# A change to a kernel

A Trainium2 kernel in Tile for eight cores. Each change is traced through the code before it is run; then its result is given, and at the end why.

## The inputs

From the reference program:

~~~python
kernel_name = 'mk_prb_d1_jaxref_r4_90f3e0'
~~~

The reference program's inputs, by name, type and shape, before any split over the cores:

~~~text
L0_attn_x: bfloat16 [2, 2048, 256]
L0_attn_cpe1_w: bfloat16 [256, 1, 3]
L0_attn_cpe1_b: bfloat16 [256]
L0_attn_norm1_g: bfloat16 [256]
L0_attn_norm1_b: bfloat16 [256]
L0_attn_in_w: bfloat16 [256, 256]
L0_attn_in_b: bfloat16 [256]
L0_attn_actp_w: bfloat16 [256, 256]
L0_attn_actp_b: bfloat16 [256]
L0_attn_dwc_w: bfloat16 [256, 1, 3]
L0_attn_dwc_b: bfloat16 [256]
L0_attn_qk_w: bfloat16 [256, 512]
L0_attn_qk_b: bfloat16 [512]
L0_attn_lepe_w: bfloat16 [256, 1, 3]
L0_attn_lepe_b: bfloat16 [256]
L0_attn_out_w: bfloat16 [256, 256]
L0_attn_out_b: bfloat16 [256]
L0_attn_cpe2_w: bfloat16 [256, 1, 3]
L0_attn_cpe2_b: bfloat16 [256]
L0_attn_norm2_g: bfloat16 [256]
L0_attn_norm2_b: bfloat16 [256]
L0_attn_fc1_w: bfloat16 [256, 1024]
L0_attn_fc1_b: bfloat16 [1024]
L0_attn_fc2_w: bfloat16 [1024, 256]
L0_attn_fc2_b: bfloat16 [256]
L0_ffn_w1_w: bfloat16 [1024, 256]
L0_ffn_w1_s: bfloat16 [1024]
L0_ffn_w2_w: bfloat16 [1024, 256]
L0_ffn_w2_s: bfloat16 [1024]
L0_ffn_h1_w: bfloat16 [1024, 1024]
L0_ffn_h1_s: bfloat16 [1024]
L0_ffn_h2_w: bfloat16 [1024, 1024]
L0_ffn_h2_s: bfloat16 [1024]
L0_ffn_w3_w: bfloat16 [256, 1024]
L0_ffn_w3_s: bfloat16 [256]
~~~

## The kernel

This version passes the check below.

~~~python
from contextlib import ExitStack
import numpy as np
import ml_dtypes
import concourse.bass as bass
from concourse import mybir
ALL = ("core_a", "core_b", "hbm")
A = "L0_attn_"
F = "L0_ffn_"
BF = mybir.dt.bfloat16
FP = mybir.dt.float32
ACT = mybir.ActivationFunctionType
OP = mybir.AluOpType
GROUPS = [list(range(8))]
N = 512
E = N + 8
SEQ = 2048
C = 256
def input_shard_spec():
    return {
        F + "w1_w": (ALL, None),
        F + "w2_w": (ALL, None),
        F + "h1_w": (ALL, None),
        F + "h2_w": (ALL, None),
        F + "w3_w": (None, ALL),
    }
def _masks():
    t = np.zeros((8, 128, 10), np.float32)
    for r in range(8):
        t[r, :, 0] = float(r % 4 != 0)
        t[r, :, 1] = float(r % 4 != 3)
        for s in range(8):
            t[r, :, 2 + s] = float(s // 4 == r // 4)
    return t
def _blocks():
    return np.kron(np.eye(8), np.ones((16, 16))).astype(ml_dtypes.bfloat16)
def kernel(tc, ins, outs):
    nc = tc.nc
    V, S, P, T = nc.vector, nc.scalar, nc.gpsimd, nc.tensor
    out = outs[0]
    mask_t = nc.inline_tensor(_masks(), name="edge_masks")
    ident_t = nc.inline_tensor(np.eye(128).astype(ml_dtypes.bfloat16), name="ident_mat")
    block_t = nc.inline_tensor(_blocks(), name="block_mats")
    ET = mybir.EngineType
    with ExitStack() as es:
        cp = es.enter_context(tc.sbuf_pool(name="cp", bufs=1))
        sp = es.enter_context(tc.sbuf_pool(name="sp", bufs=2))
        pf = es.enter_context(tc.psum_pool(name="pf", bufs=3))
        ps1 = es.enter_context(tc.psum_pool(name="ps1", bufs=1))
        pa = es.enter_context(tc.psum_pool(name="pa", bufs=2))
        def sb(name, shape, dt=BF):
            return cp.tile(shape, dt, name=name)
        def psf(name="f"):
            return pf.tile([128, 512], FP, name=name, tag="f")
        def pst(name="ft"):
            return pf.tile([128, 1024], BF, name=name, tag="f")
        def pss(name="s", dt=FP):
            return ps1.tile([128, 512 if dt == FP else 1024], dt, name=name, tag="s")
        def psa(name="a"):
            return pa.tile([128, 2, 512], FP, name=name, tag="a")
        es.enter_context(tc.manual_schedule(engines={ET.PE, ET.Activation, ET.DVE, ET.Pool, ET.SP}))
        pid = nc.sync.partition_id()
        dz = sb("dz", [128, 512])
        V.memset(dz[:], 0.0)
        ident_s = sb("ident_s", [128, 128])
        ident = ident_s[:]
        nc.scalar.dma_start(out=ident, in_=ident_t[:, :])
        wn = sb("wn", [128, 2, C])
        nc.scalar.dma_start(out=wn[:, 0], in_=ins[F + "w1_w"][:, :])
        nc.scalar.dma_start(out=wn[:, 1], in_=ins[F + "w2_w"][:, :])
        nc.scalar.preload_act_table_set("sqrt_and_others")
        h1n = sb("h1n", [128, 1024])
        nc.scalar.dma_start(out=h1n[:], in_=ins[F + "h1_w"][:, :])
        xflat = ins[A + "x"][:, :, :].rearrange("b l c -> (b l) c")
        x_sb = sb("x_sb", [128, 4, C])
        for h in range(2):
            nc.sync.dma_start(
                out=x_sb[:, 2 * h:2 * h + 2],
                in_=xflat[bass.ds(pid * N + h * 256, 256), :].rearrange("(t p) c -> p t c", p=128),
            )
        xh = sb("xh", [8, C])
        h2n = sb("h2n", [128, 1024])
        nc.sync.dma_start(out=h2n[:], in_=ins[F + "h2_w"][:, :])
        nc.sync.dma_start(out=xh[0:4, :], in_=xflat[bass.ds((pid * N + N) % 4096, 4), :])
        nc.sync.dma_start(out=xh[4:8, :], in_=xflat[bass.ds((pid * N + 4092) % 4096, 4), :])
        msk = sb("msk", [128, 10], FP)
        nc.sync.dma_start(out=msk[:], in_=mask_t[bass.ds(pid, 1), :, :].rearrange("o p k -> (o p) k"))
        cols = {}
        class Vecs:
            def __init__(self, tag, vecs, convs):
                self.tag = tag
                self.nr = sum(n for _, n, _ in vecs)
                self.ncv = 2 * len(convs)
                self.rows = sb("rows" + tag, [self.nr, 128])
                self.crows = sb("crows" + tag, [self.ncv, 384])
                self.ncol = self.nr + 3 * self.ncv
                self.vb = sb("vb" + tag, [128, self.ncol])
                self.vf = sb("vf" + tag, [128, self.ncol], FP)
                for j, (nme, eng) in enumerate(convs):
                    eng.dma_start(
                        out=self.crows[2 * j:2 * j + 2, :],
                        in_=ins[nme][:, :, :].rearrange("(t p) o k -> t (p o k)", t=2),
                    )
                    for c in range(2):
                        for k in range(3):
                            cols[(nme, 3 * c + k)] = (self, self.nr + k * self.ncv + 2 * j + c)
                pos = 0
                for nme, n, eng in vecs:
                    eng.dma_start(out=self.rows[pos:pos + n, :], in_=ins[nme][:].rearrange("(t p) -> t p", p=128))
                    for k in range(n):
                        cols[(nme, k)] = (self, pos + k)
                    pos += n
            def turn(self, copy):
                ps = pss("vt" + self.tag, BF)
                T.transpose(ps[:, 0:self.nr], self.rows[:], ident[0:self.nr, 0:self.nr])
                cv = self.crows[:].rearrange("r (n k) -> r k n", k=3)
                for k in range(3):
                    o = self.nr + k * self.ncv
                    T.transpose(ps[:, o:o + self.ncv], cv[:, k], ident[0:self.ncv, 0:self.ncv])
                copy(self.vf[:], ps[:, 0:self.ncol])
            def narrow(self, copy):
                copy(self.vb[:], self.vf[:])
        def vec(nme, k, n=1, b=False):
            g, c0 = cols[(nme, k)]
            return (g.vb if b else g.vf)[:, c0:c0 + n]
        SY, SC, PO = nc.sync, nc.scalar, nc.gpsimd
        early = Vecs(
            "E",
            [(F + "w1_s", 8, PO), (F + "w2_s", 8, PO), (A + "cpe1_b", 2, PO)],
            [(A + "cpe1_w", PO)],
        )
        we = [sb(f"we{j}", [128, 8, 256]) for j in range(2)]
        h1e = sb("h1e", [128, 8, 1024])
        h2e = sb("h2e", [128, 8, 1280])
        kve = sb("kve", [128, 8, 34], FP)
        oe = [sb(f"oe{t}", [128, 8, C if t < 3 else 128]) for t in range(5)]
        cc = es.enter_context(
            tc.collective(
                replica_groups=GROUPS,
                shared_outs=[we[0][:], we[1][:], h1e[:], h2e[:], kve[:]] + [o[:] for o in oe],
                sems=10,
            )
        )
        mid = Vecs(
            "M",
            [(A + "norm1_g", 2, PO), (A + "norm1_b", 2, PO), (A + "in_b", 2, SY), (A + "actp_b", 2, SY),
             (A + "dwc_b", 2, SY), (F + "w3_s", 2, SY)],
            [(A + "dwc_w", PO)],
        )
        w3n = sb("w3n", [128, 2, 128])
        def wload(nme, n_o):
            rows = ins[A + nme].shape[0] // 128
            t = sb(nme, [128, rows, n_o])
            nc.sync.dma_start(out=t[:], in_=ins[A + nme][:, :].rearrange("(t p) o -> p t o", p=128))
            return t
        late = Vecs(
            "L",
            [(F + "h1_s", 8, SY), (A + "qk_b", 4, SY), (A + "lepe_b", 2, SY), (F + "h2_s", 8, SY),
             (A + "out_b", 2, SY), (A + "cpe2_b", 2, SY), (A + "norm2_g", 2, SY), (A + "norm2_b", 2, SY),
             (A + "fc1_b", 8, SY)],
            [(A + "lepe_w", SY), (A + "cpe2_w", SY)],
        )
        inw = wload("in_w", 256)
        nc.sync.dma_start(out=w3n[:], in_=ins[F + "w3_w"][:, :].rearrange("(t p) i -> p t i", p=128))
        actw = wload("actp_w", 256)
        qkw = wload("qk_w", 512)
        kb2 = sb("kb2", [2, 256])
        V.memset(kb2[:], 1.0)
        nc.sync.dma_start(out=kb2[0:1, :], in_=ins[A + "qk_b"][256:512].rearrange("(o n) -> o n", o=1))
        bh = sb("bh", [128, 128])
        nc.sync.dma_start(out=bh[:], in_=block_t[:, :])
        blk = bh[:]
        outw = wload("out_w", 256)
        fb2 = sb("fb2", [128, C])
        nc.sync.dma_start(out=fb2[:], in_=ins[A + "fc2_b"][:].partition_broadcast(128))
        fc1w = wload("fc1_w", 1024)
        fc2w = wload("fc2_w", 256)
        eps = sb("eps", [128, 1], FP)
        V.memset(eps[:], 1e-5)
        avgm = sb("avgm", [128, 128])
        V.memset(avgm[:], 1.0 / 256)
        avg = sb("avg", [128, 1])
        V.memset(avg[:], 1.0 / 256)
        half = sb("half", [128, 6], FP)
        V.memset(half[:], -0.5)
        ones2 = sb("ones2", [2, 128])
        V.memset(ones2[:], 1.0)
        neg1 = sb("neg1", [128, 1], FP)
        V.memset(neg1[:], -1.0)
        zeps = sb("zeps", [128, 1], FP)
        V.memset(zeps[:], 1e-6 * SEQ)
        mv = sb("mv", [128, 5, 2], FP)
        V.memset(mv[:], 1.0)
        vT = sb("vT", [128, 4, 2, 129])
        V.memset(vT[:, :, :, 128:129], 1.0)
        def gather(dst, src, k):
            inc = cc.remote_dma_broadcast_einops(dst[:], src, remote_sem=cc.sems[k], repeat="R p f -> S p R f")
            cc.wait_inc(cc.sems[k], inc, acquire=[dst[:]])
        def spin(n):
            p = pss("spin")
            for _ in range(n):
                T.matmul(p[:], dz[:, 0:128], dz[:], start=True, stop=True)
        spin(5)
        wm = sb("wm", [128, 512])
        ps = pst()
        for j in range(2):
            for ic in range(2):
                T.transpose(ps[:, (j * 2 + ic) * 128:(j * 2 + ic + 1) * 128], wn[:, j, ic * 128:(ic + 1) * 128], ident)
        S.copy(wm[:], ps[:, 0:512])
        gather(we[0], wm[:, 0:256], 0)
        gather(we[1], wm[:, 256:512], 8)
        spin(3)
        xn = sb("xn", [128, 4, C])
        xnh = sb("xnh", [8, C])
        xT2 = sb("xT2", [128, 2, E])
        xT = [xT2[:, c] for c in range(2)]
        st = sb("st", [128, 5, 6], FP)
        rs = sb("rs", [128, 5], FP)
        srcs = [(x_sb[:, t], xn[:, t], 128) for t in range(4)] + [(xh[:], xnh[:], 8)]
        def stats(t):
            src, dst, np_ = srcs[t]
            V.bn_stats(st[0:np_, t], src)
        def aggr(t):
            V.bn_aggr(mv[0:srcs[t][2], t], st[0:srcs[t][2], t])
        for lo in (0, 2):
            stats(lo)
            stats(lo + 1)
            aggr(lo)
            aggr(lo + 1)
            S.activation(rs[:, lo:lo + 2], mv[:, lo:lo + 2, 1], ACT.Sqrt, bias=eps[:])
        h1m = sb("h1m", [128, 1024])
        h2m = sb("h2m", [128, 1280])
        ph1, ph2 = pst("ph1"), pst("ph2")
        def turn8(p, w):
            for ic in range(8):
                T.transpose(p[:, ic * 128:(ic + 1) * 128], w[:, ic * 128:(ic + 1) * 128], ident)
        def norm0(t):
            src, dst, np_ = srcs[t]
            V.tensor_scalar(dst, src, mv[0:np_, t, 0:1], rs[0:np_, t:t + 1], OP.subtract, OP.mult)
        pxt = [pst("pxt0"), pa.tile([128, 2048], BF, name="pxt1", tag="a")]
        def turnx(t):
            for c in range(2):
                T.transpose(pxt[c][:, t * 128:(t + 1) * 128], xn[:, t, c * 128:(c + 1) * 128], ident)
        V.reciprocal(rs[:, 0:2], rs[:, 0:2])
        norm0(0)
        norm0(1)
        turn8(ph1, h1n)
        S.preload_act_table_set("silu_and_others")
        S.copy(h1m[:], ph1[:])
        gather(h1e, h1m[:], 1)
        turnx(0)
        turnx(1)
        V.reciprocal(rs[:, 2:4], rs[:, 2:4])
        norm0(2)
        norm0(3)
        stats(4)
        turnx(2)
        turnx(3)
        for c in range(2):
            V.tensor_copy(xT[c][:, 4:516], pxt[c][:, 0:512])
        turn8(ph2, h2n)
        S.copy(h2m[:, 0:1024], ph2[:])
        aggr(4)
        early.turn(V.tensor_copy)
        rh = sb("rh", [8, 1], FP)
        V.tensor_scalar(rh[:], mv[0:8, 4, 1:2], 1e-5, None, OP.add)
        P.tensor_tensor(rs[0:8, 4:5], rh[:], half[0:8, 0:1], OP.pow)
        def conv_mid(dst, src, c, nme, lo, hi, mid):
            V.tensor_scalar(dst[:, lo:hi], src[:, lo:hi], mid, vec(A + nme + "_b", c), OP.mult, OP.add)
        def conv_tap(dst, src, c, nme, lo, hi, k):
            V.scalar_tensor_tensor(
                dst[:, lo:hi], src[:, lo - 1 + k:hi - 1 + k], vec(A + nme + "_w", 3 * c + k), dst[:, lo:hi],
                OP.mult, OP.add)
        def conv(dst, src, nme, lo, hi, mid):
            for c in range(2):
                conv_mid(dst[c], src[c], c, nme, lo, hi, mid(c))
            for k in (0, 2):
                for c in range(2):
                    conv_tap(dst[c], src[c], c, nme, lo, hi, k)
        def plus1(nme):
            w = sb(nme + "p", [128, 2], FP)
            V.tensor_scalar(w[:], vec(A + nme, 1, 2), 1.0, None, OP.add)
            return w
        def halves(lo, hi):
            m = (hi - lo) // 2
            return [(0, lo, m), (1, lo + m, m)]
        def groups(lo, hi):
            m = (hi - lo) // 2
            n = -(-m // 3)
            n += (m - n) % 2
            return n, [(h, l + o, o) for h, l, _ in halves(lo, hi) for o in (0, n - n % 2, m - n)]
        def v2(ap, lo, hi):
            return ap[:, lo:hi].rearrange("p (h m) -> p h m", h=2)
        class Norm:
            def __init__(self, dst, src, lo, hi, g):
                self.dst, self.src, self.lo, self.hi, self.g = dst, src, lo, hi, g
                self.m = (hi - lo) // 2
                self.n, self.gs = groups(lo, hi)
                self.xcs, self.sqs = [], []
            def mean(self):
                self.p = psa("mean")
                for h, l, n in halves(self.lo, self.hi):
                    for c in range(2):
                        T.matmul(self.p[:, h, 0:n], avgm[:], self.src[c][:, l:l + n], start=c == 0, stop=c == 1)
            def center(self, o):
                xc = sp.tile([128, 2, self.m], BF, name=f"xc{o}")
                V.tensor_tensor(xc[:], v2(self.src[o], self.lo, self.hi), self.p[:, :, 0:self.m], OP.subtract)
                self.xcs.append(xc)
            def square(self, o):
                sq = sp.tile([128, 2, self.m], BF, name=f"sq{o}")
                if o == 0:
                    S.activation(sq[:], self.xcs[0][:], ACT.Square)
                else:
                    V.tensor_tensor(sq[:], self.xcs[1][:], self.xcs[1][:], OP.mult)
                self.sqs.append(sq)
            def rstd(self):
                vps = pss("vps")
                n = self.n
                for k, (h, l, o) in enumerate(self.gs):
                    for c in range(2):
                        T.matmul(vps[0:n, k:k + 1], self.sqs[c][:, h, o:o + n], avg[:], start=c == 0, stop=c == 1)
                rv = sp.tile([128, 6], FP, name="rv")
                self.r = sp.tile([128, 6], BF, name="rstd")
                V.tensor_scalar(rv[0:n], vps[0:n, 0:6], 1e-5, None, OP.add)
                P.tensor_tensor(self.r[0:n], rv[0:n], half[0:n], OP.pow)
            def spread(self):
                n = self.n
                self.rb = rb = psa("rb")
                for k, (h, l, o) in enumerate(self.gs):
                    T.matmul(rb[:, h, o:o + n], self.r[0:n, k:k + 1].broadcast_to([n, 128]), ident[0:n, 0:n],
                             start=True, stop=True)
            def scale(self, c):
                V.scalar_tensor_tensor(v2(self.dst[c], self.lo, self.hi), self.xcs[c][:], vec(A + self.g, c),
                                       self.rb[:, :, 0:self.m], OP.mult, OP.mult)
        def mm(src, w, o0, lo, hi):
            p = psa()
            for h, l, n in halves(lo, hi):
                for c in range(2):
                    T.matmul(p[:, h, 0:n], w[:, c, o0:o0 + 128], src[c][:, l:l + n], start=c == 0, stop=c == 1)
            return p[:, :, 0:(hi - lo) // 2]
        def edges(eng, t, lo):
            k = 516 - lo
            e = t[:, lo:lo + 2 * k].rearrange("p (e k) -> p e k", e=2)[:, :, 0:4 - lo]
            eng.tensor_tensor(e, e, msk[:, 0:2].unsqueeze(2).broadcast_to([128, 2, 4 - lo]), OP.mult)
        def fold(name, ws, no, nb, biases):
            ps = pss("fold")
            t = sb(name, [128, no * len(ws)], FP)
            for k, w in enumerate(ws):
                for o in range(no):
                    for c in range(2):
                        T.matmul(ps[:, k * no + o:k * no + o + 1], w[:, c, o * 128:(o + 1) * 128],
                                 vec(A + nb, c, b=True), start=c == 0, stop=c == 1)
            for k, bias in enumerate(biases):
                V.tensor_tensor(t[:, k * no:(k + 1) * no], ps[:, k * no:(k + 1) * no], vec(A + bias, 0, no), OP.add)
            return t
        w3s = sb("w3s", [128, 2, 128])
        hh = [sb(f"hh{o}", [128, N]) for o in range(8)]
        g1 = [sb(f"g1_{o}", [128, N]) for o in range(8)]
        g2 = [sb(f"g2_{o}", [128, N]) for o in range(8)]
        gm = [sb(f"gm{o}", [128, N]) for o in range(8)]
        held = {}
        def f1m(o, wide=False):
            if wide:
                p = psa()
                pu, pv = p[:, 0], p[:, 1]
            else:
                pu, pv = psf()[:], psf()[:]
            held[o] = pu, pv
            f1h(o, 0)
            f1h(o, 1)
        def f1h(o, j):
            for c in range(2):
                T.matmul(held[o][j], we[j][:, o, c * 128:(c + 1) * 128], xT[c][:, 4:4 + N], start=c == 0, stop=c == 1)
        us = {}
        def f1u(o):
            us[o] = sp.tile([128, N], BF, name="u", bufs=3)
            S.activation(us[o][:], held[o][0], ACT.Silu, scale=vec(F + "w1_s", o))
        def f1p(o, on_pool=False):
            if o not in us:
                f1u(o)
            u, pv = us[o], held.pop(o)[1]
            if on_pool:
                w = sp.tile([128, N], BF, name="pvs", bufs=3)
                S.activation(w[:], pv, ACT.Copy, scale=vec(F + "w2_s", o))
                P.tensor_tensor(hh[o][:], u[:], w[:], OP.mult)
            else:
                V.scalar_tensor_tensor(hh[o][:], pv, vec(F + "w2_s", o), u[:], OP.mult, OP.mult)
        def hm(dst, src, w, s, o, ts=slice(0, N), p=None, some=range(8)):
            n = ts.stop - ts.start
            if some[0] == 0:
                p = psf() if p is None else p
                held[(s, o)] = dst[o][:, ts], p[:, 0:n], vec(F + s, o)
            for i in some:
                T.matmul(held[(s, o)][1], w[:, o, i * 128:(i + 1) * 128], src[i][:, ts], start=i == 0, stop=i == 7)
        def hp(s, o):
            dst, p, sc = held.pop((s, o))
            S.activation(dst, p, ACT.Gelu, scale=sc)
        def f2m(o, p=None, some=range(8)):
            hm(g1, hh, h1e, "h1_s", o, p=p, some=some)
        def f2p(o):
            hp("h1_s", o)
        def f2(o):
            f2m(o)
            f2p(o)
        parts = [slice(0, 256), slice(256, 384), slice(384, 512)]
        def f3(hf, o):
            hm(g2, g1, h2e, "h2_s", o, parts[hf])
            hp("h2_s", o)
        x1 = [sb(f"x1_{c}", [128, E]) for c in range(2)]
        xn2 = [sb(f"xn2_{c}", [128, E]) for c in range(2)]
        xi = [sb(f"xi{c}", [128, 1032]) for c in range(2)]
        xc = [sb(f"xc{c}", [128, E]) for c in range(2)]
        v = [sb(f"v{c}", [128, 1032]) for c in range(2)]
        ar = [sb(f"ar{c}", [128, E]) for c in range(2)]
        q = [sb(f"q{c}", [128, E]) for c in range(2)]
        le = [sb(f"le{c}", [128, E]) for c in range(2)]
        ao = [sb(f"ao{c}", [128, E]) for c in range(2)]
        x2p = [sb(f"x2p{c}", [128, 1032]) for c in range(2)]
        x2 = [sb(f"x2_{c}", [128, E]) for c in range(2)]
        xn3 = [sb(f"xn3_{c}", [128, E]) for c in range(2)]
        pu01, pv01 = psa("pu01"), psa("pv01")
        for o in range(2):
            held[o] = pu01[:, o], pv01[:, o]
            f1h(o, 0)
        cpe1p = plus1("cpe1_w")
        norm0(4)
        f1h(0, 1)
        phx = pss("phx", BF)
        for c in range(2):
            T.transpose(phx[:, c * 8:c * 8 + 8], xnh[:, c * 128:(c + 1) * 128], ident[0:8, 0:8])
        f1h(1, 1)
        phv = phx[:, 0:16].rearrange("p (c k) -> p c k", c=2)
        V.tensor_scalar(xT2[:, :, 0:4], phv[:, :, 4:8], msk[:, 0:1], None, OP.mult)
        V.tensor_scalar(xT2[:, :, 516:520], phv[:, :, 0:4], msk[:, 1:2], None, OP.mult)
        conv(x1, xT, "cpe1", 1, 519, lambda c: cpe1p[:, c:c + 1])
        f1u(0)
        f1u(1)
        f1p(0, True)
        f1p(1, True)
        f1m(2)
        f1p(2, True)
        f1m(3, True)
        f1p(3, True)
        f1m(4)
        mid.turn(V.tensor_copy)
        norm1 = Norm(xn2, x1, 1, 519, "norm1_g")
        norm1.mean()
        f1u(4)
        norm1.center(0)
        norm1.center(1)
        norm1.square(0)
        norm1.square(1)
        mid.narrow(V.tensor_copy)
        f1m(5, True)
        f1u(5)
        held[6] = psf()[:], psf()[:]
        f1h(6, 0)
        norm1.rstd()
        f1h(6, 1)
        f1p(4)
        f1p(5, True)
        f1p(6, True)
        iab = fold("iab", [inw, actw], 2, "norm1_b", ["in_b", "actp_b"])
        inb, actb = iab[:, 0:2], iab[:, 2:4]
        f1m(7)
        f1u(7)
        norm1.spread()
        norm1.scale(0)
        norm1.scale(1)
        f1p(7)
        for oc in range(2):
            P.tensor_scalar(w3s[:, oc], w3n[:, oc], vec(F + "w3_s", oc), None, OP.mult)
        late.turn(V.tensor_copy)
        late.narrow(V.tensor_copy)
        f2m(0, some=range(0, 5))
        for o in range(2):
            p = mm(xn2, inw, o * 128, 1, 519)
            S.activation(v2(xi[o], 1, 519), p, ACT.Identity, bias=inb[:, o:o + 1])
            edges(V, xi[o], 1)
            conv_mid(xc[o], xi[o], o, "dwc", 2, 518, vec(A + "dwc_w", 3 * o + 1))
            if o == 0:
                conv_tap(xc[0], xi[0], 0, "dwc", 2, 518, 0)
        conv_tap(xc[0], xi[0], 0, "dwc", 2, 518, 2)
        conv_tap(xc[1], xi[1], 1, "dwc", 2, 518, 0)
        conv_tap(xc[1], xi[1], 1, "dwc", 2, 518, 2)
        pw3 = pss("pw3", BF)
        for oc in range(2):
            T.transpose(pw3[:, oc * 128:(oc + 1) * 128], w3s[:, oc], ident)
        V.tensor_copy(h2m[:, 1024:1280], pw3[:, 0:256])
        gather(h2e, h2m[:], 2)
        f2m(0, some=range(5, 8))
        pr = [mm(xn2, actw, o * 128, 3, 517) for o in range(2)]
        for o in range(2):
            S.activation(v2(ar[o], 3, 517), pr[o], ACT.Silu, bias=actb[:, o:o + 1])
            S.activation(v[o][:, 2:518], xc[o][:, 2:518], ACT.Silu)
            P.tensor_scalar(v[o][:, 2:4], v[o][:, 2:4], msk[:, 0:1], None, OP.mult)
            P.tensor_scalar(v[o][:, 516:518], v[o][:, 516:518], msk[:, 1:2], None, OP.mult)
        f2m(1)
        pvt = pss("pvt", BF)
        def turnv(c):
            for t in range(4):
                k0 = (t * 2 + c) * 128
                T.transpose(pvt[:, k0:k0 + 128], v[c][:, 4 + t * 128:4 + (t + 1) * 128], ident)
        turnv(0)
        f2m(2, some=range(0, 4))
        turnv(1)
        V.tensor_copy(vT[:, :, :, 0:128], pvt[:].rearrange("p (t c n) -> p t c n", t=4, c=2))
        kT = sb("kT", [128, 4, 256])
        kps = [psa("kp")[:, 0], pss("kp")[:]]
        ek = sb("ek", [128, 2, 512])
        for t2 in range(2):
            for t in range(2):
                o = kps[t2][:, t * 256:(t + 1) * 256]
                tok = 4 + (2 * t2 + t) * 128
                T.matmul(o, ones2[:], kb2[:], start=True, stop=False)
                for c in range(2):
                    T.matmul(o, v[c][:, tok:tok + 128], qkw[:, c, 256:512], start=False, stop=c == 1)
            S.activation(ek[:, t2], kps[t2], ACT.Exp, bias=neg1[:])
            V.scalar_tensor_tensor(kT[:, 2 * t2:2 * t2 + 2].rearrange("p t n -> p (t n)"), ek[:, t2], 1.0, kps[t2],
                                   OP.min, OP.max)
        f2m(2, some=range(4, 8))
        qb1 = sb("qb1", [128, 2], FP)
        V.tensor_scalar(qb1[:], vec(A + "qk_b", 0, 2), 1.0, None, OP.add)
        def q_mm(o):
            p = mm(v, qkw, o * 128, 3, 517)
            e = sp.tile([128, 514], BF, name="eq")
            ev = e[:].rearrange("p (h m) -> p h m", h=2)
            S.activation(ev, p, ACT.Exp, bias=vec(A + "qk_b", o))
            return o, p, e, ev
        def q_max(o, p, e, ev):
            V.tensor_scalar(e[:], e[:], 1.0, None, OP.min)
            V.scalar_tensor_tensor(v2(q[o], 3, 517), p, qb1[:, o:o + 1], ev, OP.add, OP.max)
        q0 = q_mm(0)
        wide = psa("f2w")
        f2m(3, wide[:, 0])
        q_max(*q0)
        q1 = q_mm(1)
        kvp = pss("kvp")
        for c in range(2):
            for t in range(4):
                T.matmul(kvp[:, c * 129:(c + 1) * 129], kT[:, t, c * 128:(c + 1) * 128], vT[:, t, c],
                         start=t == 0, stop=t == 3)
        kvx = sb("kvx", [128, 2, 128], FP)
        kvm = sb("kvm", [128, 34], FP)
        for c in range(2):
            V.tensor_tensor(kvx[:, c], kvp[:, c * 129:c * 129 + 128], blk, OP.mult)
            V.tensor_reduce(kvm[:, c * 16:(c + 1) * 16], kvx[:, c].rearrange("p (h e) -> p e h", e=16),
                            mybir.AxisListType.X, OP.add)
            V.tensor_copy(kvm[:, 32 + c:33 + c], kvp[:, c * 129 + 128:c * 129 + 129])
        gather(kve, kvm[:], 3)
        q_max(*q1)
        f2m(4, wide[:, 1])
        f2p(0)
        f2p(1)
        f2p(2)
        cpe2p = plus1("cpe2_w")
        xr = sb("xr", [128, 4, C])
        for t in range(4):
            P.tensor_tensor(xr[:, t], x_sb[:, t], fb2[:], OP.add)
        f2p(3)
        f2p(4)
        kvw = sb("kvw", [128, 8, 34], FP)
        kvs = sb("kvs", [128, 34], FP)
        V.tensor_tensor(kvw[:], kve[:], msk[:, 2:10].unsqueeze(2).broadcast_to([128, 8, 34]), OP.mult)
        V.tensor_reduce(kvs[:], kvw[:].rearrange("p r f -> p f r"), mybir.AxisListType.X, OP.add)
        kvd = sb("kvd", [128, 2, 128])
        ksd = sb("ksd", [128, 2, 128])
        for c in range(2):
            V.tensor_scalar(ksd[:, c], blk, kvs[:, 32 + c:33 + c], None, OP.mult)
        zs = []
        lns = []
        S.preload_act_table_set("natural_log_exp_and_others")
        for c in range(2):
            den = psa("den")
            for h, l, m in halves(3, 517):
                T.matmul(den[:, h, 0:m], ksd[:, c], q[c][:, l:l + m], start=True, stop=True)
            ln = sp.tile([128, 2, 257], FP, name="ln")
            S.activation(ln[:], den[:, :, 0:257], ACT.Ln, bias=zeps[:])
            lns.append(ln)
        for c in range(2):
            z = sp.tile([128, 2, 257], BF, name="z")
            S.activation(z[:], lns[c][:], ACT.Exp, scale=-1.0)
            zs.append(z)
        for c in range(2):
            V.tensor_tensor(kvd[:, c].rearrange("p (h e) -> p h e", e=16),
                            kvs[:, c * 16:(c + 1) * 16].unsqueeze(1).broadcast_to([128, 8, 16]),
                            blk.rearrange("p (h e) -> p h e", e=16), OP.mult)
        conv(le, v, "lepe", 3, 517, lambda c: vec(A + "lepe_w", 3 * c + 1))
        f2m(5)
        for c in range(2):
            pn = psa("pn")
            for h, l, m in halves(3, 517):
                T.matmul(pn[:, h, 0:m], kvd[:, c], q[c][:, l:l + m], start=True, stop=True)
            V.tensor_tensor(v2(ao[c], 3, 517), pn[:, :, 0:257], zs[c][:], OP.mult)
            V.tensor_tensor(ao[c][:, 3:517], ao[c][:, 3:517], le[c][:, 3:517], OP.add)
            V.tensor_tensor(ao[c][:, 3:517], ao[c][:, 3:517], ar[c][:, 3:517], OP.mult)
        f2m(6)
        f2p(5)
        f2p(6)
        f2(7)
        for o in range(2):
            p = mm(ao, outw, o * 128, 3, 517)
            V.scalar_tensor_tensor(v2(x2p[o], 3, 517), p, vec(A + "out_b", o), v2(x1[o], 3, 517), OP.add, OP.add)
            edges(P, x2p[o], 3)
        conv(x2, x2p, "cpe2", 4, 516, lambda c: cpe2p[:, c:c + 1])
        fc1b = fold("fc1b", [fc1w], 8, "norm2_b", ["fc1_b"])
        for o in range(0, 5):
            f3(0, o)
        norm2 = Norm(xn3, x2, 4, 516, "norm2_g")
        norm2.mean()
        norm2.center(0)
        norm2.center(1)
        norm2.square(0)
        norm2.square(1)
        f3(0, 5)
        f3(0, 6)
        norm2.rstd()
        f3(0, 7)
        f3(1, 0)
        f3(1, 1)
        norm2.spread()
        norm2.scale(0)
        norm2.scale(1)
        for o in range(2, 6):
            f3(1, o)
        om = sb("om", [128, 4, C])
        oflat = out[:, :, :].rearrange("b l c -> (b l) c").rearrange("(r t p) c -> t p r c", r=8, t=4)
        def fc1(o):
            p = psf()
            for c in range(2):
                T.matmul(p[:], fc1w[:, c, o * 128:(o + 1) * 128], xn3[c][:, 4:4 + N], start=c == 0, stop=c == 1)
            S.activation(gm[o][:], p[:], ACT.Gelu, bias=fc1b[:, o:o + 1])
        def last(t, lo, hi, k, sem):
            p = psf()
            tt = slice(t * 128, (t + 1) * 128)
            n = hi - lo
            for i in range(8):
                T.matmul(p[:, 0:n], g2[i][:, tt], h2e[:, i, 1024 + lo:1024 + hi], start=i == 0, stop=False)
            for c in range(lo // 128, hi // 128):
                o = c * 128 - lo
                T.matmul(p[:, o:o + 128], x2[c][:, 4 + t * 128:4 + (t + 1) * 128], ident, start=False, stop=False)
            for i in range(8):
                T.matmul(p[:, 0:n], gm[i][:, tt], fc2w[:, i, lo:hi], start=False, stop=i == 7)
            V.tensor_tensor(om[:, t, lo:hi], p[:, 0:n], xr[:, t, lo:hi], OP.add)
            gather(oe[k], om[:, t, lo:hi], sem)
            nc.sync.dma_start(out=oflat[t][:, :, lo:hi], in_=oe[k][:])
        for o in range(4):
            fc1(2 * o)
            fc1(2 * o + 1)
            if o < 2:
                f3(1, 6 + o)
        last(0, 0, C, 0, 4)
        last(1, 0, C, 1, 5)
        last(2, 0, C, 2, 6)
        for o in range(8):
            f3(2, o)
        last(3, 0, 128, 3, 7)
        last(3, 128, C, 4, 9)
~~~

## The check

Each version is built for the chip and then run in the instruction-level simulator with its race detector on. The run must end, and the outputs must be finite and agree with the reference within bounds. A version can fail by a data race, a semaphore race, a deadlock, NaN or inf, wrong values, a read of memory that it has not written, or a refusal by the build. The simulator fills memory that was never written with NaN and refuses most reads of bytes that still belong to an earlier tile. Tile gives a tile its slot at its first write; tiles of one tag take their slots in the order in which the code first writes them, while other ready work may be reordered; a deadlock over slots is found when the kernel is built. The race detector takes semaphore waits and drains, with what follows from them, as order. Queue order serves between TensorE's matmuls and transposes, except in the row-tile case below; on another engine it does not order a compute instruction's write after an earlier compute instruction's read, whatever the distance. It also counts as data races, when nothing orders them, two engines on one PSUM bank and 32-partition quadrant, reads included; two matmuls from different row tiles of one tiling mode into one bank and quadrant; and two Pool instructions in which different Q7 cores both read or both write the same 16 partitions, the cores being counted from each operand's start partition. A wait on an engine's compute instruction covers its earlier compute instructions. Most reads of SBUF or PSUM bytes last written under another tensor's name are refused, padding included.

## Change 1, to the kernel above

~~~diff
--- before.py
+++ after.py
@@ -152,6 +152,9 @@
             t = sb(nme, [128, rows, n_o])
             nc.sync.dma_start(out=t[:], in_=ins[A + nme][:, :].rearrange("(t p) o -> p t o", p=128))
             return t
+        inw = wload("in_w", 256)
+        actw = wload("actp_w", 256)
+        nc.sync.dma_start(out=w3n[:], in_=ins[F + "w3_w"][:, :].rearrange("(t p) i -> p t i", p=128))
         late = Vecs(
             "L",
             [(F + "h1_s", 8, SY), (A + "qk_b", 4, SY), (A + "lepe_b", 2, SY), (F + "h2_s", 8, SY),
@@ -159,9 +162,6 @@
              (A + "fc1_b", 8, SY)],
             [(A + "lepe_w", SY), (A + "cpe2_w", SY)],
         )
-        inw = wload("in_w", 256)
-        nc.sync.dma_start(out=w3n[:], in_=ins[F + "w3_w"][:, :].rearrange("(t p) i -> p t i", p=128))
-        actw = wload("actp_w", 256)
         qkw = wload("qk_w", 512)
         kb2 = sb("kb2", [2, 256])
         V.memset(kb2[:], 1.0)
@@ -500,10 +500,30 @@
             for t in range(4):
                 k0 = (t * 2 + c) * 128
                 T.transpose(pvt[:, k0:k0 + 128], v[c][:, 4 + t * 128:4 + (t + 1) * 128], ident)
+        qb1 = sb("qb1", [128, 2], FP)
+        V.tensor_scalar(qb1[:], vec(A + "qk_b", 0, 2), 1.0, None, OP.add)
+        def q_mm(o):
+            p = mm(v, qkw, o * 128, 3, 517)
+            e = sp.tile([128, 514], BF, name="eq")
+            ev = e[:].rearrange("p (h m) -> p h m", h=2)
+            S.activation(ev, p, ACT.Exp, bias=vec(A + "qk_b", o))
+            return o, p, e, ev
+        def q_max(o, p, e, ev):
+            V.tensor_scalar(e[:], e[:], 1.0, None, OP.min)
+            V.scalar_tensor_tensor(v2(q[o], 3, 517), p, qb1[:, o:o + 1], ev, OP.add, OP.max)
+        def lepe(c, k):
+            lo, hi = 3, 517
+            if k == 1:
+                conv_mid(le[c], v[c], c, "lepe", lo, hi, vec(A + "lepe_w", 3 * c + 1))
+            else:
+                conv_tap(le[c], v[c], c, "lepe", lo, hi, k)
         turnv(0)
         f2m(2, some=range(0, 4))
         turnv(1)
         V.tensor_copy(vT[:, :, :, 0:128], pvt[:].rearrange("p (t c n) -> p t c n", t=4, c=2))
+        lepe(0, 1)
+        lepe(1, 1)
+        lepe(0, 0)
         kT = sb("kT", [128, 4, 256])
         kps = [psa("kp")[:, 0], pss("kp")[:]]
         ek = sb("ek", [128, 2, 512])
@@ -517,23 +537,10 @@
             S.activation(ek[:, t2], kps[t2], ACT.Exp, bias=neg1[:])
             V.scalar_tensor_tensor(kT[:, 2 * t2:2 * t2 + 2].rearrange("p t n -> p (t n)"), ek[:, t2], 1.0, kps[t2],
                                    OP.min, OP.max)
+            if t2 == 0:
+                lepe(1, 0)
         f2m(2, some=range(4, 8))
-        qb1 = sb("qb1", [128, 2], FP)
-        V.tensor_scalar(qb1[:], vec(A + "qk_b", 0, 2), 1.0, None, OP.add)
-        def q_mm(o):
-            p = mm(v, qkw, o * 128, 3, 517)
-            e = sp.tile([128, 514], BF, name="eq")
-            ev = e[:].rearrange("p (h m) -> p h m", h=2)
-            S.activation(ev, p, ACT.Exp, bias=vec(A + "qk_b", o))
-            return o, p, e, ev
-        def q_max(o, p, e, ev):
-            V.tensor_scalar(e[:], e[:], 1.0, None, OP.min)
-            V.scalar_tensor_tensor(v2(q[o], 3, 517), p, qb1[:, o:o + 1], ev, OP.add, OP.max)
         q0 = q_mm(0)
-        wide = psa("f2w")
-        f2m(3, wide[:, 0])
-        q_max(*q0)
-        q1 = q_mm(1)
         kvp = pss("kvp")
         for c in range(2):
             for t in range(4):
@@ -547,17 +554,13 @@
                             mybir.AxisListType.X, OP.add)
             V.tensor_copy(kvm[:, 32 + c:33 + c], kvp[:, c * 129 + 128:c * 129 + 129])
         gather(kve, kvm[:], 3)
-        q_max(*q1)
-        f2m(4, wide[:, 1])
-        f2p(0)
-        f2p(1)
-        f2p(2)
-        cpe2p = plus1("cpe2_w")
-        xr = sb("xr", [128, 4, C])
-        for t in range(4):
-            P.tensor_tensor(xr[:, t], x_sb[:, t], fb2[:], OP.add)
-        f2p(3)
-        f2p(4)
+        wide = psa("f2w")
+        f2m(3, wide[:, 0])
+        q_max(*q0)
+        q1 = q_mm(1)
+        lepe(0, 2)
+        S.preload_act_table_set("gelu_and_others")
+        f2m(4, wide[:, 1], some=range(0, 5))
         kvw = sb("kvw", [128, 8, 34], FP)
         kvs = sb("kvs", [128, 34], FP)
         V.tensor_tensor(kvw[:], kve[:], msk[:, 2:10].unsqueeze(2).broadcast_to([128, 8, 34]), OP.mult)
@@ -566,26 +569,36 @@
         ksd = sb("ksd", [128, 2, 128])
         for c in range(2):
             V.tensor_scalar(ksd[:, c], blk, kvs[:, 32 + c:33 + c], None, OP.mult)
-        zs = []
-        lns = []
-        S.preload_act_table_set("natural_log_exp_and_others")
-        for c in range(2):
-            den = psa("den")
+        q_max(*q1)
+        dns = []
+        def den(c):
+            p = psa("den")
             for h, l, m in halves(3, 517):
-                T.matmul(den[:, h, 0:m], ksd[:, c], q[c][:, l:l + m], start=True, stop=True)
-            ln = sp.tile([128, 2, 257], FP, name="ln")
-            S.activation(ln[:], den[:, :, 0:257], ACT.Ln, bias=zeps[:])
-            lns.append(ln)
-        for c in range(2):
-            z = sp.tile([128, 2, 257], BF, name="z")
-            S.activation(z[:], lns[c][:], ACT.Exp, scale=-1.0)
-            zs.append(z)
+                T.matmul(p[:, h, 0:m], ksd[:, c], q[c][:, l:l + m], start=True, stop=True)
+            dn = sp.tile([128, 2, 257], FP, name="dn")
+            S.activation(dn[:], p[:, :, 0:257], ACT.Identity, bias=zeps[:])
+            dns.append(dn)
+        den(0)
+        f2m(4, some=range(5, 8))
+        f2p(0)
+        den(1)
+        f2m(5)
+        f2p(1)
+        f2p(2)
         for c in range(2):
             V.tensor_tensor(kvd[:, c].rearrange("p (h e) -> p h e", e=16),
                             kvs[:, c * 16:(c + 1) * 16].unsqueeze(1).broadcast_to([128, 8, 16]),
                             blk.rearrange("p (h e) -> p h e", e=16), OP.mult)
-        conv(le, v, "lepe", 3, 517, lambda c: vec(A + "lepe_w", 3 * c + 1))
-        f2m(5)
+        zs = []
+        for c in range(2):
+            z = sp.tile([128, 2, 257], FP, name="z")
+            V.reciprocal(z[:], dns[c][:])
+            zs.append(z)
+        lepe(1, 2)
+        f2m(6)
+        f2p(3)
+        f2p(4)
+        f2p(5)
         for c in range(2):
             pn = psa("pn")
             for h, l, m in halves(3, 517):
@@ -593,9 +606,11 @@
             V.tensor_tensor(v2(ao[c], 3, 517), pn[:, :, 0:257], zs[c][:], OP.mult)
             V.tensor_tensor(ao[c][:, 3:517], ao[c][:, 3:517], le[c][:, 3:517], OP.add)
             V.tensor_tensor(ao[c][:, 3:517], ao[c][:, 3:517], ar[c][:, 3:517], OP.mult)
-        f2m(6)
-        f2p(5)
         f2p(6)
+        cpe2p = plus1("cpe2_w")
+        xr = sb("xr", [128, 4, C])
+        for t in range(4):
+            P.tensor_tensor(xr[:, t], x_sb[:, t], fb2[:], OP.add)
         f2(7)
         for o in range(2):
             p = mm(ao, outw, o * 128, 3, 517)
~~~

### Trace

1. The diff in order.
 - Loads: `inw`, `actw` and the `w3n` DMA move ahead of `late` on the SP queue.
 - After `turnv`: `qb1`, `q_mm` and `q_max` move up, and a new `lepe(c, k)` splits the old `conv(le, ...)` into six calls.
 - `lepe(0,1)`, `lepe(1,1)`, `lepe(0,0)` follow the `vT` copy, and `lepe(1,0)` sits in the `t2` loop.
 - `kvp` and `gather(kve, ...)` come before `wide`, `f2m(3)`, `q_max(*q0)` and `q_mm(1)`.
 - `f2m(4)` is split 0..4 and 5..7, and the preload becomes `gelu_and_others`.
 - `den(c)` becomes a function with an Identity into `dn`. `z` is fp32 from `V.reciprocal`.
 - `f2p`, `f2m(5)`, `f2m(6)`, `cpe2p` and `xr` change place.

2. Loads. Is every name defined before its use? `w3n = sb(...)` and `def wload` both stand above the new lines. The tiles are distinct in `cp` with `bufs=1`, so no slot is shared. `late` rows arrive later. Their first reader is `late.turn`, which Tile orders on the DMA. `inw` is first read in `fold("iab", ...)`, and `w3n` by Pool before `pw3`. Closed.

3. `qb1` reads `vec(A + "qk_b", 0, 2)`, columns of `late.vf`, written by `late.turn(V.tensor_copy)` far above. Both helpers are defined before `q_mm(0)`.

4. Is `le` fully built, in the right order? For c=0: k=1 by `conv_mid` writes `le[0][:, 3:517]`, then k=0 adds, then k=2 adds after `q_max(*q0)`. For c=1: k=1, then k=0 inside the loop at t2=0, then k=2 after the reciprocals. Each chain starts with the write, and all six precede the `le[c]` reads in the `ao` adds. Reads cover `v[c]` columns 2..517: the Silu writes 2:518, and the Pool edge writes touch 2:4 and 516:518 earlier in the code, so the dependency is tracked. Weights are in `late.vf`. The values are those of the old `conv`.

5. Tag `a`, two slots X and Y of two banks each. First writes in code order: `kp`, q0, `wide`, q1, den0, den1, pn0, pn1.
 - `kp` takes X and q0 takes Y. `wide` needs X, freed by the t2=0 Exp and the `kT` write, both earlier on S and V.
 - q1 needs Y, freed by q0's Exp and `q_max(*q0)`. The latter precedes anything on V that needs q1.
 - den0 needs Y again, freed by `q_max(*q1)`. On V that follows `kvw`, `kvs` and `ksd`, which need the gather of `kvm`. `kvm` comes from `kvp`, issued on TensorE before `wide`. No cycle.
 - den1 needs Y after den0's Identity, which on S precedes `f2p(0)`.
 - pn0 takes Y after den1's Identity. pn1 takes X after `f2p(3)` and `f2p(4)`, which S reaches without needing `pn`.

6. Does tag `f`, three slots, block? `f2m(0)`, `f2m(1)` and `f2m(2)` hold all three. `f2m(5)` needs `f2p(0)`: S runs den0's Identity and then `f2p(0)`, both fed by TensorE work ahead of `f2m(5)`. `f2m(6)` needs `f2p(1)`, after den1's Identity; den1's matmuls are ahead of `f2m(5)`. `f2p(3)` and `f2p(4)` read `wide`, finished before den1. `f2p(5)` needs `f2m(5)`. `f2(7)` takes the slot freed by `f2p(2)`. No circular wait.

7. Tag `s`, one slot: `pvt`, `kp`, `kvp` in that order. `pvt` is freed by the `vT` copy on V. The three `lepe` calls that follow it need only `v`. `kp` is freed by the t2=1 Exp and the `kT` write. `kvp` is then read by V, and the next tile, `fc1b`'s fold, comes much later. Closed.

8. Does the split `f2m(4)` keep its accumulation? With `some=range(0, 5)`, `some[0] == 0` stores `held[("h1_s", 4)]` on `wide[:, 1]`, and i=0 has `start=True`. `range(5, 8)` skips the store and reads `held[...][1]`, with `stop` at i=7. The den0 matmuls between go to Y. The Trainium skill's PSUM page says `first_mm` clears only the bank holding its output, and Y's banks are not `wide`'s. The `f2m(2)` split keeps its own `f` bank. `f2p(4)` comes after the second part.

9. Table sets. q1's Exp is issued before the preload. After it S runs Identity and Gelu only, until other Gelu calls. The Trainium skill's ScalarE page names `gelu_and_others` with gelu as anchor and counts cheap functions such as identity as filler in every set. Nothing later needs Ln or Exp.

10. `dn` and `z`. Identity with `bias=zeps[:]` gives den + 1e-6·SEQ, the old Ln argument, over `p[:, :, 0:257]`. `halves(3, 517)` gives m=257 twice, so all columns read are written. `V.reciprocal` gives exactly what Exp(−Ln) gave. `dn` and `z` have two slots each for two tiles, both `dn` written before the reciprocals. The `ao` product has one PSUM input (`pn`) and one fp32 SBUF input, legal on VectorE. q is at least a small positive elu+1, as before, so den keeps its sign.

11. Space: `dn` equals the old `ln` (2 × 2056 bytes), and `z` grows from 2 × 1028 to 2 × 2056, plus 2056 bytes. A rough sum of all tiles comes to about 204,000 bytes against about 212,800 usable, so about 8 KiB is left; small-tile padding takes part of that.

12. `den(0)` reads `ksd` and `q[0]`, both written by V earlier in code. `den(1)` reads `q[1]`, written by `q_max(*q1)` before it. `kvd` is written before `pn`. `cpe2p` precedes `conv(x2, ...)`, and `xr` precedes `last`. The `xr` operations on Pool start every operand at partition 0, so each core keeps its own 16 partitions.

13. `gather(kve, ...)` keeps semaphore 3, used once, with its wait and `acquire` inside the helper. `kve` has no earlier reader. No semaphore is added.

14. Weighing: no fault found. The riskiest access is den0 taking slot Y while `wide` stays held across the gather. It is closed by `q_max(*q1)`, which stands before `den(0)` and waits only on work ahead of it. The forecast is a pass, with remaining doubt on space and on unseen builder behaviour.

Verdict before the run: it passes the check (chance of passing: 87 in 100).

### Result

The version passed the check.

## Why change 1 passed

A near version was refused by the build:

~~~text
ValueError: Not accumulating in float32! This might be a precision bug. Fix or silence `with nc.allow_low_precision(reason=...):`
~~~

From that version to this one:

~~~diff
--- before.py
+++ after.py
@@ -592,5 +592,5 @@
         zs = []
         for c in range(2):
-            z = sp.tile([128, 2, 257], BF, name="z")
+            z = sp.tile([128, 2, 257], FP, name="z")
             V.reciprocal(z[:], dns[c][:])
             zs.append(z)
~~~

The easiest place to break was the new denominator path. The old code made `z` with `S.activation(z[:], lns[c][:], ACT.Exp, scale=-1.0)` into a BF tile; the change makes it with `V.reciprocal(z[:], dns[c][:])`. The near version kept `z = sp.tile([128, 2, 257], BF, name="z")` and was refused with "Not accumulating in float32!". Its only difference is `BF` against `FP`, so the dtype of the reciprocal's output decides. The rule comes from the message, a builder check. The reciprocals of the kernel before the change write only `rs`, which is `FP`, and its BF `z` came from a ScalarE activation, which was built without complaint.

The rest holds because each consumer finds its producer earlier in the code. `q_max(*q1)` stands before `den(0)` and, with q1's Exp, frees the slot of tag `a` that `den(0)` takes while `wide` still holds the other. `f2m(4)` resumes with `some=range(5, 8)` on the stored `held` entry, so `start` is given only at i=0. The six `lepe` calls keep `conv_mid` first for each c, and both chains end before the `ao` adds.

On a chip. No chip run of this version is shown, and a pass in the simulator leaves that open.

The trace in hindsight. The forecast was right. Steps 4, 5, 6 and 8 close the ordering risks; the pass settles the doubts on space and slots. Step 10 covers the slots of `z` and the product's operands but never asks whether the builder takes the reciprocal's output dtype, the one point where the near version broke; step 11 sees the fp32 `z` only as bytes. Step 10 is false in "exactly what Exp(−Ln) gave": the old `z` was a BF tile made through activation tables, so the values agree only approximately. Step 9 leaves out the `ACT.Square` of `norm2.square(0)`, which S also runs after the preload. Step 11 does not show its addition, but the printed tile shapes do sum to about 204,000 bytes.

To carry over. When a reciprocal moves from a ScalarE Exp(−Ln) pair to `V.reciprocal`, check that its output tile is fp32, since the builder refused a bf16 one here.
